# A change to a kernel

A Trainium2 kernel in raw Bass. Each change is traced through the code before it is run; then its result is given, and at the end why.

## The inputs

From the reference program:

~~~python
kernel_name = 'mk_decoder_postln_d1_seqx_r8_5c6ec9'
~~~

The reference program's inputs, by name, type and shape:

~~~text
x: float32 [16, 64, 256]
ctx_1024: float32 [16, 64, 128]
L0_attn_Wq: float32 [256, 256]
L0_attn_Wk: float32 [256, 256]
L0_attn_Wv: float32 [256, 256]
L0_attn_Wo: float32 [256, 256]
L0_attn_Wbeta: float32 [256, 16]
L0_attn_ln_w: float32 [16, 16]
L0_attn_ln_b: float32 [16, 16]
L0_attn_Wg1: float32 [256, 16]
L0_attn_Wg2: float32 [16, 256]
L0_attn_norm_w: float32 [256]
L0_xattn_Wq: float32 [256, 2048]
L0_xattn_Wk: float32 [128, 2048]
L0_xattn_Wv: float32 [128, 2048]
L0_xattn_Wo: float32 [2048, 256]
L0_xattn_gq: float32 [128]
L0_xattn_gk: float32 [128]
L0_ffn_w_gate_up: float32 [1408, 256]
L0_ffn_w_down: float32 [256, 704]
~~~

## The kernel

This version passes the check below. Parts that the changes do not touch are left out, as marked.

~~~python
from contextlib import ExitStack
import concourse.bass as bass
from concourse import mybir
F32 = mybir.dt.float32
BF16 = mybir.dt.bfloat16
ALU = mybir.AluOpType
ACT = mybir.ActivationFunctionType
AX = mybir.AxisListType
P = 128
B, T, D = 16, 64, 256
H, DH, C = 16, 16, 16
NCH = T // C
KT = D // P
XH, XD, CD = 16, 128, 128
FF = 704
NT = B * T // P
CW = KT * B * C
G = KT * B
# ... lines 19 to 21 left out
FP = FF // 2
ROUND = 12582912.0
TTT_EPS, RMS_EPS, LN_EPS, Q_EPS = 1e-6, 1e-5, 1e-5, 1e-8
BANK = 512
GW = 2 * C + 32
# ... lines 27 to 29 left out
def decoder_block(nc, x, ctx_in, Wq, Wk, Wv, Wo, Wbeta, ln_w, ln_b, Wg1, Wg2, norm_w,
                  XWq, XWk, XWv, XWo, gq, gk, w1_in, w2_in, out):
    stack = ExitStack()
    with stack:
        slab_words = 53200
        stack.enter_context(nc.sbuf_tensor("slab", [P, slab_words], F32))
        base = nc.sbuf_base - slab_words * 4
        cursor = [0]
        at_of = {}
        def place(name, words, dtype=F32, parts=P, over=None):
            n = words if dtype == F32 else words * 2
            if over:
                at_of[name] = at_of[over]
                return nc.alloc_sbuf_tensor_at(name, [parts, n], dtype, offset=base + at_of[over] * 4)
            at_of[name] = cursor[0]
            t = nc.alloc_sbuf_tensor_at(name, [parts, n], dtype, offset=base + cursor[0] * 4)
            cursor[0] += (words + 7) // 8 * 8
            assert cursor[0] <= slab_words, (name, cursor[0])
            return t
        ident = place("ident", P)
        ident_b = place("ident_b", P // 2, BF16)
        ones = place("ones", P)
        mask_h = place("mask_h", 32)
        tri = place("tri", C)
        eps_t = place("eps_t", 8)
        mhalf = place("mhalf", 16)
        gqs = place("gqs", 8)
        gks = place("gks", 8)
        ctx2 = place("ctx2", B * CD)
        mvo = place("mvo", XH * D)
        w1t = place("w1t", KT * FF, BF16)
        w2t = place("w2t", NK2 * D // 2, BF16)
        s1 = place("s1", 2 * FF)
        s2 = place("s2", D)
        wo = place("wo", KT * D)
        ogt = place("ogt", KT * B * T)
        kt_at = cursor[0]
        kt = place("kt", XH * B * T)
        after_kt = cursor[0]
        cursor[0] = kt_at
        w1n = place("w1n", NW1 * D)
        w1q = place("w1q", NW1 * D // 2, BF16)
        w2n = place("w2n", KT * FF)
        xwv = place("xwv", XH * XD)
        xwo = place("xwo", XH * D)
        assert cursor[0] <= kt_at + 6 * XH * P
        cursor[0] = kt_at + 6 * XH * P
        xt = place("xt", KT * B * T)
        xwvt = place("xwvt", XH * CD)
        assert cursor[0] <= after_kt
        cursor[0] = at_of["ctx2"] + G * (C + 32)
        ksq3 = place("ksq3", BANK)
        assert cursor[0] <= at_of["mvo"]
        cursor[0] = after_kt
        ak = place("ak", G * (C + 32), over="ctx2")
        ttt_at = cursor[0]
        kq = place("kq", NCH * G * 2 * C)
        xn = place("xn", NT * D, over="kq")
        xwk = place("xwk", XH * XD)
        ctxt = place("ctxt", B * T)
        krow = place("krow", BANK, over="ctxt")
# ... lines 91 to 96 stand in the diff
        wR, wb, w2R = (place(n, KT * 32) for n in ("wR", "wb", "w2R"))
        nwc = place("nwc", KT * 32)
        chain_at = cursor[0]
        kR = place("kR", NCH * CW)
        tmp1 = place("tmp1", NCH * CW, over="ogt")
        wk, wq, wv = (place(n, KT * D) for n in ("wk", "wq", "wv"))
        wbeta = place("wbeta", KT * H)
        wbg = place("wbg", KT * P)
        wg1 = place("wg1", KT * DH)
        wg2 = place("wg2", D)
        bgt = place("bgt", B * T)
        ss = place("ss", NCH * G)
        sd = place("sd", NCH * G)
        diag = place("diag", NW1 * P)
        w2q = place("w2q", KT * FF // 2, BF16)
        prelim_end = cursor[0]
        cursor[0] = chain_at
        khR, sq, gwx, xh = (place(n, w) for n, w in (("khR", CW), ("sq", CW), ("gwx", 2 * CW), ("xh", CW)))
        gw, gx = gwx[:, 0:CW], gwx[:, CW:2 * CW]
        dd = place("dd", CW, over="khR")
        uR = place("uR", CW, over="sq")
        us_ = place("us_", CW, over="gwx")
        ub = place("ub", 2 * CW)
        st = place("st", 2 * CW)
        sup = place("sup", CW)
        m12 = place("m12", 2 * G)
        m1, m2 = m12[:, 0:G], m12[:, G:2 * G]
        vs, sdc, rs, rn = (place(n, G) for n in ("vs", "sdc", "rs", "rn"))
        qhR, osq, oR = (place(n, CW) for n in ("qhR", "osq", "oR"))
        ovs, osd, ors = (place(n, G) for n in ("ovs", "osd", "ors"))
        cursor[0] = max(cursor[0], prelim_end)
        kb = place("kb", 2 * CW)
        wsc = place("wsc", 16)
        winv = place("winv", 16)
        ksq0, ksq1 = (place(n, BANK) for n in ("ksq0", "ksq1"))
        cursor[0] = at_of["ors"] + G
        ksq2 = place("ksq2", BANK)
        assert cursor[0] <= at_of["kb"]
        ksq = (ksq0, ksq1, ksq2, ksq3)
        cursor[0] = at_of["wR"]
        rr = place("rr", D)
        assert cursor[0] <= chain_at
        cursor[0] = chain_at
        qt = place("qt", XH * P)
        pr = place("pr", 2 * XH * T)
        assert cursor[0] <= at_of["sup"]
# ... lines 143 to 151 left out
        cursor[0] = at_of["kq"] + NT * D
        x1t = place("x1t", 2 * KT * P)
        qsq = place("qsq", 2 * BANK)
        qsum = place("qsum", 2 * P)
        rw = place("rw", D)
        assert cursor[0] <= at_of["xwk"]
        cxp = place("cxp", XH * P)
        gs = place("gs", FF)
        assert cursor[0] <= at_of["pR"]
        xwq = []
        for n, at in enumerate((at_of["pR"], at_of["qbR"], at_of["sgR"], at_of["pR"] + KT * BANK)):
            cursor[0] = at
            xwq.append(place("xwq%d" % n, KT * BANK))
        cursor[0] = at_of["qbR"] + KT * BANK
        us = place("us", FF)
        assert cursor[0] <= at_of["sgR"]
        cursor[0] = at_of["sgR"] + KT * BANK
# ... lines 169 to 171 left out
        assert cursor[0] <= at_of["wR"]
        ps = stack.enter_context(nc.psum_tensor("ps", [P, 8 * BANK], F32))
        def bank(n, w=BANK, at=0):
            return ps[:, n * BANK + at:n * BANK + at + w]
# ... lines 176 to 178 left out
        def sem(name):
            if name not in sems:
                sems[name] = stack.enter_context(nc.semaphore(name))
            return sems[name]
        def groups(ap, w):
            return ap.rearrange("p (g w) -> p g w", w=w)
# ... lines 185 to 192 left out
        def mask_of(h):
            return mask_h[:, h * C:h * C + 1]
        kq_g = kq[:, :].rearrange("p (g t s) -> p t g s", t=2, s=C)
        def kq_half(t, c, hh):
            return kq_g[:, t, (c * KT + hh) * B:(c * KT + hh + 1) * B]
        def chunk_half(t, c, hh):
            return groups(t[:, (c * KT + hh) * B * C:(c * KT + hh + 1) * B * C], C)
        def feature_half(t, hh):
            return t[:, :].rearrange("p (c a b s) -> p a c b s", c=NCH, a=KT, b=B)[:, hh]
        EARLY = (slice(0, 2), slice(2, NT))
        def of_tiles(t, w, part):
            n = CW // KT // NT // w
            return t[:, 0:KT * NT * n * w].rearrange("p (a g w) -> p a g w", a=KT, w=w)[:, :, part.start * n:part.stop * n]
        def sums_of(t, part):
            return t[:, 0:G].rearrange("p (a g) -> p a g", a=KT)[:, :, 2 * part.start:2 * part.stop]
# ... lines 208 to 290 left out
        def _(sp):
# ... lines 292 to 321 left out
            def roots_to_rows(half):
# ... lines 323 to 328 left out
                sp.dma_start(kinv[:, half * T:(half + 1) * T], kroot[half].rearrange("b h t -> (b h) t")).then_inc(sem("k_roots_in"), 16)
            def scales_out(half):
                sp.wait_ge(sem("k_inverted"), 1)
                sp.dma_start(kscale[half * B // 2:(half + 1) * B // 2, :].rearrange("b (h t) -> (b h) t", t=T),
                             kinv[:, half * T:(half + 1) * T]).then_inc(sem("k_scales_out"), 16)
# ... lines 334 to 340 left out
            def load_xwq(qn):
                load(xwq[qn][:, :].rearrange("p (k n) -> p k n", k=KT),
                     XWq[:, qn * BANK:(qn + 1) * BANK].rearrange("(k p) n -> p k n", p=P), "xwq%d" % qn)
# ... lines 344 to 359 left out
            scales_out(1)
            o = out.rearrange("b t d -> (b t) d")
            for i in range(NT + 3):
                if i >= 3:
                    t = i - 3
                    sp.wait_ge(sem("x3_ready"), t + 1)
                    sp.dma_start(o[t * P:(t + 1) * P, :], x3[:, (t % 2) * D:(t % 2 + 1) * D]).then_inc(sem("stored%d" % (t % 2)), 16)
                if i + 2 < NT:
                    scale_rows(i + 2)
            sp.wait_ge(sem("stored0"), 16 * (NT // 2))
            sp.wait_ge(sem("stored1"), 16 * (NT // 2))
        @block.tensor
        def _(pe):
            mm = nc.tensor.matmul
            def wait(pair):
                pe.wait_ge(*pair)
            def open_job(kind, *key):
                n = index_of[(kind, key)]
                if n >= 8:
                    wait(emptied_by(bank_left(n)))
                return job_banks[n]
            def done(ins):
                ins.then_inc(sem("job_done"), 1)
            def tiles(h):
                for g in range(h * B, (h + 1) * B):
                    for j in range(4):
                        yield g, j, slice(32 * j, 32 * j + 32)
            def scores_ttt(c, h):
                if h == 0:
                    pe.wait_ge(sem("kb_ready"), 2 * (c + 1))
                    if c >= 1:
                        pe.wait_ge(sem("at_ready"), c)
                for g, j, part in tiles(h):
                    col = ((c * G + g) * 2 + 1) * C
# ... lines 394 to 405 stand in the diff
                pe.wait_ge(sem("kbr_ready"), c + 1)
                pe.wait_ge(sem("ub_ready"), 4 * (2 * c + h + 1))
                w = C + 32 if c < NCH - 1 else C
                for g, j, part in tiles(h):
                    last = mm(ps[part, g * GW + C:g * GW + C + w], ub[part, g * 32:(g + 1) * 32],
                              ak[part, g * (C + 32):g * (C + 32) + w],
                              start=c == 0 and g % (BANK // GW) == 0, stop=True, skip_group_check=True)
                last.then_inc(sem("mg_done"), 1)
            pe.wait_ge(sem("consts"), 2)
            for n in range(4):
                half, kt_ = n // 2, n % 2
                if kt_ == 0:
                    pe.wait_ge(sem("ld_x%d" % half), 64)
                bk = open_job("xt", n)
                for t in range(4):
                    i = half * 4 + t
                    last = nc.tensor.transpose(bank(bk, P, t * P), xn[:, i * D + kt_ * P:i * D + (kt_ + 1) * P], ident[:, :])
                done(last)
            def projected(kind, w, hh, half):
                bk = open_job(kind, hh, half)
                for k in range(KT):
                    last = mm(bank(bk), w[:, k * D + hh * P:k * D + (hh + 1) * P],
                              xt[:, k * B * T + half * BANK:k * B * T + (half + 1) * BANK], start=k == 0, stop=k == KT - 1)
                done(last)
            pe.wait_ge(sem("ld_wk"), 16)
            for half in range(2):
                wait(emptied_by(2 * half))
                wait(emptied_by(2 * half + 1))
                for hh in range(KT):
                    projected("k", wk, hh, half)
            for kind, w in (("q", wq), ("v", wv)):
                pe.wait_ge(sem("ld_w" + kind), 16)
                for hh in range(KT):
                    for half in range(2):
                        projected(kind, w, hh, half)
            pe.wait_ge(sem("wbg_ready"), 2 * KT)
            for half in range(2):
                bk = open_job("beta", half)
                for k in range(KT):
                    last = mm(bank(bk), wbg[:, k * P:(k + 1) * P],
                              xt[:, k * B * T + half * BANK:k * B * T + (half + 1) * BANK], start=k == 0, stop=k == KT - 1)
                done(last)
            pe.wait_ge(sem("ld_ctx"), 32)
            for n in range(2):
                bk = open_job("ctxt", n)
                for t in range(8):
                    b = n * 8 + t
                    last = nc.tensor.transpose(bank(bk, T, t * T), ctx2[0:T, b * CD:(b + 1) * CD], ident[0:T, 0:T])
# ... lines 454 to 456 left out
            for hh in range(KT):
                for half in range(2):
                    bk = open_job("gate", hh, half)
                    done(mm(bank(bk), wg2[:, hh * P:(hh + 1) * P], bgt[:, half * BANK:(half + 1) * BANK], start=True, stop=True))
            pe.wait_ge(sem("ld_xwv"), 16)
            for n in range(4):
                bk = open_job("xwvt", n)
                for t in range(4):
                    h = n * 4 + t
                    last = nc.tensor.transpose(bank(bk, P, t * P), xwv[:, h * XD:(h + 1) * XD], ident[:, :])
# ... lines 467 to 470 left out
            for n in range(3):
                bk = open_job("s1", n)
                w = min(BANK, NW1 * P - n * BANK)
                last = mm(bank(bk, w), ones[:, :], diag[:, n * BANK:n * BANK + w], start=True, stop=True)
# ... lines 475 to 477 left out
            for n in range(4):
                k, part = n // 2, n % 2
                bk = open_job("w1t", n)
                o = bank(bk).bitcast(BF16)
                lo, hi = (0, 6) if part == 0 else (6, NW1)
# ... lines 483 to 487 left out
            for n in range(8):
                bk = open_job("mvo", n)
                for t in range(2):
                    h = n * 2 + t
                    last = mm(bank(bk, D, t * D), xwvt[:, h * CD:(h + 1) * CD], xwo[:, h * D:(h + 1) * D], start=True, stop=True)
# ... lines 493 to 499 left out
            done(mm(bank(bk, D), ones[:, :], diag[:, 0:D], start=True, stop=True))
# ... lines 501 to 513 left out
            def warm(bk, n):
                for _ in range(n):
                    mm(bank(bk), ident_b[:, :], w1t[:, 0:BANK], start=True, stop=True)
            def key_sum(n):
# ... lines 518 to 521 left out
                mm(bank(5)[rows, :], onehot[:, at:at + 32], ksq[n % 4][:, :], start=h < 2, stop=h >= XH - 2).then_inc(sem("k_summed"), 1)
            def key_unit(n):
                if n == 0:
                    pe.wait_ge(sem("ld_xwk"), 16)
                if n < NKU:
# ... lines 527 to 529 left out
                    mm(bank(6 + n % 2), xwk[:, h * XD:(h + 1) * XD], ctxt[:, half * BANK:(half + 1) * BANK], start=True, stop=True)\
# ... lines 531 to 575 left out
            def q_quarter(i, qn):
# ... lines 577 to 584 left out
                for t in range(4):
                    for k in range(KT):
                        last = mm(bank(n % 2, P, t * P), xwq[qn][:, k * BANK + t * P:k * BANK + (t + 1) * P],
# ... lines 588 to 594 left out
            def square_sums(i, half):
                bk = open_tp("qsum", i, half)
                for j in range(2):
                    n = 4 * i + 2 * half + j
                    pe.wait_ge(sem("q_squared"), n + 1)
                    for t in range(4):
                        last = mm(ps[32 * t:32 * t + 32, bk * BANK:bk * BANK + P], onehot[:, 31 - j:63 - j],
                                  qsq[:, j * BANK + t * P:j * BANK + (t + 1) * P], start=j == 0, stop=j == 1)
                last.then_inc(sem("tp_done"), 1)
            def sums_by_token(i):
                pe.wait_ge(sem("tp_evac"), tp_of[("qsum", i, 1)] + 1)
                bk = open_tp("qss", i)
                pick = ident[:, :].rearrange("p (t r) -> p r t", t=4)[:, 0:2, :]
                for half in range(2):
                    last = mm(bank(bk, XH // 2, half * XH // 2), qsum[:, half * P:(half + 1) * P], pick, start=True, stop=True)
                last.then_inc(sem("tp_done"), 1)
            def p_transpose(i):
                pe.wait_ge(sem("p_ready"), i + 1)
                for n in range(2):
                    bk = open_tp("pt", i, n)
                    for t in range(4):
                        col = (i % 2) * XH * T + (n * 4 + t) * P
                        last = nc.tensor.transpose(bank(bk, P, t * P), pr[:, col:col + P], ident[:, :])
                    last.then_inc(sem("tp_done"), 1)
            def scores(i, heads):
# ... lines 620 to 622 left out
                for h in heads:
                    for b2 in range(2):
                        last = mm(ps[b2 * T:(b2 + 1) * T, 4 * BANK + h * T:4 * BANK + (h + 1) * T],
# ... lines 626 to 629 left out
            def context_sum(i, n):
# ... lines 631 to 638 left out
                turn_done(mm(bank(bk), ctx2[rows, b * CD:(b + 1) * CD],
                             pt[rows, :].rearrange("p (h q) -> p h q", q=P)[:, :, b2 * T:(b2 + 1) * T], start=True, stop=True))
            def attention_out(i, heads):
                for h in heads:
# ... lines 643 to 645 left out
                    last = mm(bank(turn_banks[turn_of[("y", i, 0)]], D), context_of(i)[:, h * P:(h + 1) * P],
# ... lines 647 to 656 left out
            def gate_up(i, pieces):
                pe.wait_ge(sem("tp_evac"), tp_of[("xqt", i, 0)] + 1)
                for n in pieces:
                    bk = open_turn("gu", i, n)
                    col = (n % 2) * FF + (n // 2) * FP
                    for k in range(KT):
                        last = mm(bank(bk, FP), xqt[:, k * P:(k + 1) * P], w1t[:, k * 2 * FF + col:k * 2 * FF + col + FP],
# ... lines 664 to 673 left out
            def ffn_down(i):
                pe.wait_ge(sem("tp_evac"), tp_of[("hqt", i, 0)] + 1)
                bk = open_turn("down", i)
                for k in range(NK2):
                    w = P if k < NK2 - 1 else FFL
                    last = mm(bank(bk, D), hqt[0:w, k * P:(k + 1) * P], w2t[0:w, k * D:(k + 1) * D], start=k == 0, stop=k == NK2 - 1)
                turn_done(last)
            def ttt_out(i):
                pe.wait_ge(sem("o_feat"), NCH if i < 2 else NCH + 1)
                bk = open_turn("wo", i)
                for k in range(KT):
                    last = mm(bank(bk, D), ogt[:, k * B * T + i * P:k * B * T + (i + 1) * P], wo[:, k * D:(k + 1) * D],
                              start=k == 0, stop=k == KT - 1)
                turn_done(last)
            def x1_transpose(i):
                pe.wait_ge(sem("x1_ready"), i + 1)
                bk = open_tp("x1t", i, 0)
                for k in range(KT):
                    last = nc.tensor.transpose(bank(bk, P, k * P), xn[:, i * D + k * P:i * D + (k + 1) * P], ident[:, :])
# ... lines 693 to 796 left out
        def _(act):
# ... lines 798 to 816 left out
            for hh in range(KT):
                for half in range(2):
                    bk = job_at("q", hh, half)
                    o = kq[:, :].rearrange("p (c a b t s) -> p c a t b s", c=NCH, a=KT, b=B, t=2)
                    for c in range(2):
                        ins = A(o[:, half * 2 + c, hh, 1], bank(bk, CW // 2, c * (CW // 2)).rearrange("p (b s) -> p b s", s=C), ACT.Silu)
                    emptied(ins)
            act.wait_ge(sem("k_sumsq"), 1)
            act.wait_ge(sem("consts"), 2)
            A(sd[:, :], ss[:, :], ACT.Sqrt, bias=eps_t[:, 0:1], scale=1.0).then_inc(sem("k_root"), 1)
            def chunk_halves(t, hh, half):
                return t[:, half * 2 * CW:(half + 1) * 2 * CW].rearrange("p (c a w) -> p c a w", c=2, a=KT)[:, :, hh]
            act.wait_ge(sem("wb_ready"), 2)
            for hh in range(KT):
                for half in range(2):
                    bk = job_at("v", hh, half)
                    emptied(A(chunk_halves(qbR, hh, half), bank(bk).rearrange("p (c w) -> p c w", c=2), ACT.Identity,
                              bias=wb[:, 3 * KT + hh:3 * KT + hh + 1], scale=wb[:, 2 * KT + hh:2 * KT + hh + 1]))
            for half in range(2):
                bk = job_at("beta", half)
                A(bgt[:, half * BANK:(half + 1) * BANK], bank(bk), ACT.Copy).then_inc(sem("bg_copied"), 1)
            for half in range(2):
                bk = job_at("beta", half)
                emptied(A(tmp1[:, half * BANK:(half + 1) * BANK], bank(bk), ACT.Sigmoid))
            for n in range(2):
                bk = job_at("ctxt", n)
                emptied(A(ctxt[:, n * BANK:(n + 1) * BANK], bank(bk), ACT.Copy))
            def k_blocks(c):
                if c >= 1:
                    act.wait_ge(sem("a_done"), 2 * c)
                    act.wait_ge(sem("kbr_ready"), c)
                for h in range(2):
                    A(kb[:, :].rearrange("p (g h s) -> p h g s", h=2, s=C)[:, h], kq_g[:, 0, c * G:(c + 1) * G],
                      ACT.Copy, scale=mask_of(h)).then_inc(sem("kb_ready"), 1)
            act.wait_ge(sem("ld_gain"), 32)
            act.wait_ge(sem("ld_nw"), 16 * KT)
            act.wait_ge(sem("ld_wo"), 16)
            for k in range(KT):
                A(wo[:, k * D:(k + 1) * D], wo[:, k * D:(k + 1) * D], ACT.Copy, scale=nwc[:, k:k + 1]).then_inc(sem("wo_scaled"), 1)
# ... lines 856 to 862 stand in the diff
            for hh in range(KT):
                for half in range(2):
                    bk = job_at("gate", hh, half)
                    emptied(A(chunk_halves(tmp1, hh, half), bank(bk).rearrange("p (c w) -> p c w", c=2), ACT.Sigmoid))
            for n in range(4):
                bk = job_at("xwvt", n)
                emptied(A(xwvt[:, n * BANK:(n + 1) * BANK], bank(bk), ACT.Copy))
            for n in range(3):
                bk = job_at("s1", n)
                w = min(BANK, NW1 * P - n * BANK)
                emptied(A(s1[:, n * BANK:n * BANK + w], bank(bk, w), ACT.Copy))
            for n in range(4):
                bk = job_at("w1t", n)
                k, part = n // 2, n % 2
                lo, hi = (0, 6) if part == 0 else (6, NW1)
                emptied(A(w1t[:, (k * NW1 + lo) * P:(k * NW1 + hi) * P], bank(bk).bitcast(BF16)[:, 0:(hi - lo) * P], ACT.Copy))
            k_blocks(1)
            for n in range(8):
                bk = job_at("mvo", n)
                emptied(A(mvo[:, n * BANK:(n + 1) * BANK], bank(bk), ACT.Copy))
            bk = job_at("s2", 0)
            emptied(A(s2[:, :], bank(bk, D), ACT.Copy))
            bk = job_at("w2t", 0)
            emptied(A(w2t[:, 0:3 * D], bank(bk).bitcast(BF16)[:, 0:3 * D], ACT.Copy))
            bk = job_at("w2t", 1)
            A(w2t[:, 3 * D:5 * D], bank(bk).bitcast(BF16)[:, 0:2 * D], ACT.Copy)
            emptied(A(w2t[0:FFL, 5 * D:6 * D], bank(bk)[0:FFL, :].bitcast(BF16)[:, 2 * D:3 * D], ACT.Copy))
            act.wait_ge(sem("q_terms"), KT * NCH)
            for hh in range(KT):
                o = feature_half(tmp1, hh)
                A(o, o, ACT.Copy, scale=wb[:, hh:hh + 1]).then_inc(sem("g_scaled"), 1)
            def key_unit(n):
                if n < NKU:
# ... lines 896 to 908 left out
            def state_root(c, h):
                own = slice(h * B, (h + 1) * B)
                root_of(vs[:, own], sdc[:, own], "vs_ready", 2 * (c - 1) + h + 1, "sd_ready")
# ... lines 912 to 919 left out
            def last_root(n):
                part = EARLY[n // 2]
                act.wait_ge(sem("last_sums"), n + 1)
                A(sums_of(sdc, part), sums_of(vs, part), ACT.Sqrt, bias=eps_t[:, 0:1], scale=1.0 / DH).then_inc(sem("last_sd"), 1)
# ... lines 924 to 961 left out
            def q_copy(i, qn):
# ... lines 963 to 966 left out
                A(qt[:, qn * BANK:(qn + 1) * BANK], bank(n % 2), ACT.Copy).then_inc(sem("q_copied"), 1)
            def q_square(i, qn):
# ... lines 969 to 972 left out
                A(qsq[:, (n % 2) * BANK:(n % 2 + 1) * BANK], bank(n % 2), ACT.Square).then_inc(sem("q_squared"), 1)
# ... lines 974 to 976 left out
            def tp_out(kind, i, n=0):
# ... lines 978 to 989 left out
                elif kind == "pt":
                    ins = A(pt[:, n * BANK:(n + 1) * BANK], src, ACT.Copy)
# ... lines 992 to 1104 left out
            tp_out("hqt", LT)
            norm_root(3 * NT)
        @block.vector
        def _(dve):
            V = nc.vector
            steps = [0]
            def step(ins):
                steps[0] += 1
                ins.then_inc(sem("dve_step"), 1)
                dve.wait_ge(sem("dve_step"), steps[0])
            def emptied(ins):
                ins.then_inc(sem("prep_dve"), 1)
            def job_at(kind, *key):
                n = index_of[(kind, key)]
                dve.wait_ge(sem("job_done"), n + 1)
                return job_banks[n]
            ffn_weights = {"w1": (w1n, NW1, D, w1q, slice(0, NW1)), "w2": (w2n, KT, FF, w2q, slice(NW1, NW1 + KT))}
            def weights_scale(name):
                src, n, w, q, at = ffn_weights[name]
                dve.wait_ge(sem("ld_" + name), 16)
                step(V.tensor_reduce(winv[:, at], groups(src[:, 0:n * w], w), AX.X, ALU.max, apply_absolute_value=True))
                step(V.tensor_scalar(wsc[:, at], winv[:, at], 1.0 / 127.0, Q_EPS, ALU.mult, ALU.max))
                V.reciprocal(winv[:, at], wsc[:, at]).then_inc(sem(name + "_scale"), 1)
            def weights_rounded(name):
                src, n, w, q, at = ffn_weights[name]
                dve.wait_ge(sem(name + "_scaled"), 1)
                V.tensor_scalar(q[:, 0:n * w], src[:, 0:n * w], ROUND, ROUND, ALU.add, ALU.subtract).then_inc(sem(name + "q_ready"), 1)
            for n in range(1, 4, 2):
                bk = job_at("xt", n)
                half, k = n // 2, n % 2
                o = xt[:, k * B * T:(k + 1) * B * T].rearrange("p (c b s) -> p b c s", c=NCH, b=B)[:, :, half * 2:half * 2 + 2]
                emptied(V.tensor_copy(o, bank(bk).rearrange("p (b c s) -> p b c s", b=B, c=2)))
            def row_major(t, hh, half):
# ... lines 1138 to 1143 stand in the diff
                    bk = job_at("k", hh, half)
                    emptied(V.transpose(row_major(kR, hh, half), bank(bk).rearrange("p (c w) -> p c w", c=2)))
            nk = sum(1 for j in jobs[:index_of[("k", (1, 1))] + 1] if j[2] == "dve")
            dve.wait_ge(sem("prep_dve"), nk)
            step(V.tensor_tensor(tmp1[:, :], kR[:, :], kR[:, :], ALU.mult))
            V.tensor_reduce(ss[:, :], groups(tmp1[:, :], DH), AX.X, ALU.add).then_inc(sem("k_sumsq"), 1)
            dve.wait_ge(sem("ld_wb"), 16)
            dve.wait_ge(sem("ld_wg"), 16)
            for k in range(KT):
                o = wbg[:, k * P:(k + 1) * P].rearrange("p (m r a) -> p m r a", r=DH // KT, a=KT)
                V.tensor_copy(o, wbeta[:, k * H:(k + 1) * H].rearrange("p (a m o) -> p m o a", a=KT, o=1)
                              .broadcast_to([P, H // KT, DH // KT, KT])).then_inc(sem("wbg_ready"), 1)
                dve.wait_ge(sem("wbg_ready"), 2 * k + 1)
                V.tensor_copy(o[:, :, 1], wg1[:, k * DH:(k + 1) * DH].rearrange("p (m a) -> p m a", a=KT)).then_inc(sem("wbg_ready"), 1)
            dve.wait_ge(sem("k_sumsq"), 1)
            weights_scale("w1")
            weights_scale("w2")
            dve.wait_ge(sem("k_root"), 1)
            step(V.reciprocal(ss[:, :], sd[:, :]))
            V.tensor_tensor(groups(kR[:, :], DH), groups(kR[:, :], DH), spread(ss[:, :], NCH * G, DH), ALU.mult)\
                .then_inc(sem("k_rows"), 1)
            dve.wait_ge(sem("k_rows"), 1)
            V.transpose(kq_g[:, 0], kR[:, :]).then_inc(sem("k_feat"), 1)
            dve.wait_ge(sem("prep_act"), emptied_by(index_of[("beta", (1,))])[1])
            V.transpose(sgR[:, 0:B * T], tmp1[:, 0:B * T]).then_inc(sem("tmp_free"), 1)
            dve.wait_ge(sem("tmp_free"), 1)
            step(V.tensor_scalar(negeta[:, :].rearrange("p (c a m) -> p c a m", c=NCH, a=KT),
                                 sgR[:, 0:B * T].rearrange("p (c m d) -> p c d m", c=NCH, d=DH)[:, :, 0:KT], -2.0, None, ALU.mult))
            weights_rounded("w1")
            dve.wait_ge(sem("prep_act"), emptied_by(index_of[("v", (1, 1))])[1])
            dve.wait_ge(sem("k_feat"), 1)
            def p_rows(c):
                for hh in range(KT):
                    o = chunk_half(qbR, c, hh)
                    V.scalar_tensor_tensor(out=o, in0=kq_half(0, c, hh), scalar=wb[:, hh:hh + 1], in1=o,
                                           op0=ALU.mult, op1=ALU.add).then_inc(sem("p_feat"), 1)
                dve.wait_ge(sem("p_feat"), KT * (c + 1))
                own = slice(c * CW, (c + 1) * CW)
                V.transpose(pR[:, own], qbR[:, own]).then_inc(sem("p_rows"), 1)
            p_rows(0)
            ak_g = groups(ak[:, :], C + 32)
            def kb_rows(c):
# ... lines 1186 to 1190 left out
                V.transpose(ak_g[:, :, C:C + 32], groups(kb[:, :], 32)).then_inc(sem("kbr_ready"), 1)
            def a_masked(c):
                dve.wait_ge(sem("a_done"), 2 * (c + 1))
                m = tri[:, :].rearrange("p (o s) -> p o s", o=1).broadcast_to([P, G, C])
                V.tensor_tensor(ak_g[:, :, 0:C], groups(bank(4), C), m, ALU.mult).then_inc(sem("at_ready"), 1)
            def half_bank(h, lo, hi):
                return ps[:, h * B * GW:(h + 1) * B * GW].rearrange("p (g w) -> p g w", w=GW)[:, :, lo:hi]
            def half_of(t, h, w):
                return groups(t[:, h * B * w:(h + 1) * B * w], w)
            def half(t, h, w=CW // 2):
                return t[:, h * w:(h + 1) * w]
            def state_read(c, h):
                dve.wait_ge(sem("kh_done"), 2 * (c - 1) + h + 1)
                step(V.transpose(half_of(khR, h, C), half_bank(h, 0, C)))
                step(V.tensor_tensor(half(sq, h), half(khR, h), half(khR, h), ALU.mult))
                V.tensor_reduce(half(vs, h, B), groups(half(sq, h), DH), AX.X, ALU.add).then_inc(sem("vs_ready"), 1)
            def chain(c, h):
                at = c * CW + h * CW // 2
                p = pR[:, at:at + CW // 2]
                ne = negeta[:, c * G + h * B:c * G + (h + 1) * B]
                gwx_h = half(gwx, h, CW)
                gw, gx = gwx_h[:, 0:CW // 2], gwx_h[:, CW // 2:CW]
                m12_h = half(m12, h, G)
                m1, m2 = m12_h[:, 0:B], m12_h[:, B:G]
# ... lines 1215 to 1217 left out
                step(V.tensor_tensor(groups(x, DH), groups(half(khR, h), DH), spread(r, B, DH), ALU.mult))
                step(V.tensor_tensor(groups(gw, 32), groups(x, 32), half_feature(w2R, h), ALU.mult))
                dve.wait_ge(sem("p_rows"), c + 1)
                step(V.tensor_tensor(gw, gw, p, ALU.add))
                step(V.tensor_tensor(gx, gw, x, ALU.mult))
                V.tensor_tensor(n, r, ne, ALU.mult)
                step(V.tensor_reduce(m12_h, groups(gwx_h, DH), AX.X, ALU.add))
                step(V.scalar_tensor_tensor(out=groups(d, DH), in0=spread(m1, B, DH), scalar=-1.0 / DH,
                                            in1=groups(gw, DH), op0=ALU.mult, op1=ALU.add))
                step(V.tensor_tensor(groups(gx, DH), groups(x, DH), spread(m2, B, DH), ALU.mult))
                step(V.scalar_tensor_tensor(out=d, in0=gx, scalar=-1.0 / DH, in1=d, op0=ALU.mult, op1=ALU.add))
                step(V.tensor_tensor(groups(u, DH), groups(d, DH), spread(n, B, DH), ALU.mult))
                V.stream_shuffle(usw, u, [(n + C) % 32 for n in range(32)]).then_inc(sem("u_swapped"), 1)
# ... lines 1231 to 1246 left out
                return steps[0]
            def first_chains():
                def p_half(h):
                    return groups(half(pR[:, 0:CW], h), DH)
                dve.wait_ge(sem("p_rows"), 1)
                dve.wait_ge(sem("job_done"), index_of[("gate", (1, 1))] + 1)
                n = both_halves(lambda h: V.tensor_reduce(m12[:, h * G:h * G + B], p_half(h), AX.X, ALU.add))
                both_halves(lambda h: V.tensor_scalar(half(rn, h, B), negeta[:, h * B:(h + 1) * B], TTT_EPS ** -0.5, None, ALU.mult))
                dve.wait_ge(sem("dve_step"), n)
                n = both_halves(lambda h: V.scalar_tensor_tensor(out=groups(half(dd, h), DH), in0=spread(m12[:, h * G:h * G + B], B, DH),
                                                                 scalar=-1.0 / DH, in1=p_half(h), op0=ALU.mult, op1=ALU.add))
                dve.wait_ge(sem("dve_step"), n)
                n = both_halves(lambda h: V.tensor_tensor(groups(half(uR, h), DH), groups(half(dd, h), DH),
                                                          spread(half(rn, h, B), B, DH), ALU.mult))
                dve.wait_ge(sem("dve_step"), n)
                for h in range(2):
                    V.stream_shuffle(half(us_, h), half(uR, h), [(n + C) % 32 for n in range(32)]).then_inc(sem("u_swapped"), 1)
                for h in range(2):
                    u_blocks(0, h)
            def output_terms():
                dve.wait_ge(sem("prep_act"), emptied_by(index_of[("gate", (1, 1))])[1])
                for hh in range(KT):
                    for c in range(NCH):
                        V.scalar_tensor_tensor(out=chunk_half(sgR, c, hh), in0=kq_half(1, c, hh), scalar=wb[:, KT + hh:KT + hh + 1],
                                               in1=chunk_half(tmp1, c, hh), op0=ALU.add, op1=ALU.mult).then_inc(sem("q_terms"), 1)
                dve.wait_ge(sem("q_terms"), KT * NCH)
                V.transpose(qbR[:, :], sgR[:, :]).then_inc(sem("out_terms"), 1)
            def gate_terms():
                dve.wait_ge(sem("g_scaled"), KT)
                dve.wait_ge(sem("out_terms"), 1)
                V.transpose(sgR[:, :], tmp1[:, :]).then_inc(sem("out_terms"), 1)
            def after_own_terms(c, h):
                dve.wait_ge(sem("mg_done"), 2 * c + h + 1)
                V.transpose(half_of(qhR, h, C), half_bank(h, C, 2 * C)).then_inc(sem("qh_read"), 1)
# ... lines 1281 to 1292 stand in the diff
            def output_inverse(n):
                dve.wait_ge(sem("osd_ready"), n)
                V.reciprocal(ors[:, :], osd[:, :]).then_inc(sem("ors_ready"), 1)
                dve.wait_ge(sem("ors_ready"), n)
            def mean_square(x):
                step(V.tensor_tensor(osq[:, :], x, x, ALU.mult))
                V.tensor_reduce(ovs[:, :], groups(osq[:, :], DH), AX.X, ALU.add).then_inc(sem("ovs_ready"), 1)
            def out_normed():
                step(V.tensor_tensor(groups(oR[:, :], DH), groups(qhR[:, :], DH), spread(ors[:, :], G, DH), ALU.mult))
            def out_gated(c):
                own = slice(c * CW, (c + 1) * CW)
                dve.wait_ge(sem("out_terms"), 2)
                step(V.tensor_tensor(oR[:, :], oR[:, :], sgR[:, own], ALU.mult))
                V.tensor_tensor(oR[:, :], oR[:, :], qbR[:, own], ALU.add).then_inc(sem("og_ready"), 1)
                dve.wait_ge(sem("og_ready"), c + 1)
            def out_c(c):
                step(V.tensor_tensor(groups(oR[:, :], DH), groups(oR[:, :], DH), spread(ors[:, :], G, DH), ALU.mult))
                o = ogt[:, :].rearrange("p (a b c s) -> p c a b s", a=KT, b=B, c=NCH)[:, c]
                V.transpose(o, oR[:, :]).then_inc(sem("o_feat"), 1)
            def key_scales():
                dve.wait_ge(sem("k_roots_in"), 32)
                V.reciprocal(kinv[:, :], kinv[:, :]).then_inc(sem("k_inverted"), 1)
            kb_rows(0)
            weights_rounded("w2")
            a_masked(0)
            first_chains()
            for c in range(1, NCH):
                p_rows(c)
            output_terms()
            after_own_terms(0, 0)
            gate_terms()
            after_own_terms(0, 1)
            for c in range(1, NCH):
# ... lines 1326 to 1345 left out
            def last_square(src, n):
                part = EARLY[n // 2]
                x = of_tiles(src, DH, part)
                step(V.tensor_tensor(of_tiles(xh, DH, part), x, x, ALU.mult))
                V.tensor_reduce(sums_of(vs, part), of_tiles(xh, DH, part), AX.X, ALU.add).then_inc(sem("last_sums"), 1)
            def last_scale(src, n):
                part = EARLY[n // 2]
                dve.wait_ge(sem("last_sd"), n + 1)
                step(V.reciprocal(sums_of(rs, part), sums_of(sdc, part)))
                r = sums_of(rs, part)
                r = r.rearrange("p a (g o) -> p a g o", o=1).broadcast_to([P, KT, r.shape[2], DH])
                step(V.tensor_tensor(of_tiles(sup, DH, part), of_tiles(src, DH, part), r, ALU.mult))
            def last_gate(n):
                part, own = EARLY[n // 2], slice((NCH - 1) * CW, NCH * CW)
                o = of_tiles(sup, 32, part)
                dve.wait_ge(sem("out_terms"), 2)
                step(V.tensor_tensor(o, o, of_tiles(sgR[:, own], 32, part), ALU.mult))
                step(V.tensor_tensor(o, o, of_tiles(qbR[:, own], 32, part), ALU.add))
            def last_out(n):
                part = EARLY[n // 2]
                o = ogt[:, :].rearrange("p (a b c s) -> p c a b s", a=KT, b=B, c=NCH)[:, NCH - 1, :, 2 * part.start:2 * part.stop]
                V.transpose(o, of_tiles(sup, 32, part)).then_inc(sem("o_feat"), 1)
# ... lines 1368 to 1372 left out
            last_square(sup, 1)
            output_inverse(2 * NCH - 2)
            out_c(NCH - 2)
            last_scale(sup, 1)
# ... lines 1377 to 1396 left out
            def absmax(src, col=0):
                return V.tensor_reduce(am[:, col:col + 1], src, AX.X, ALU.max, apply_absolute_value=True)
            def rounded(dst, src, scale_to, col=0):
                step(V.tensor_scalar(scale_to, am[:, col:col + 1], 1.0 / 127.0, Q_EPS, ALU.mult, ALU.max))
                step(V.reciprocal(inv[:, col:col + 1], scale_to))
                step(V.tensor_scalar(dst[0], src, inv[:, col:col + 1], ROUND, ALU.mult, ALU.add))
# ... lines 1403 to 1408 left out
            def x3_stats(t):
                step(V.scalar_tensor_tensor(out=rr[:, :], in0=yd[:, :], scalar=sh_of(t), in1=x2[:, (t % 3) * D:(t % 3 + 1) * D],
                                            op0=ALU.mult, op1=ALU.add))
# ... lines 1412 to 1437 left out
            def scores_out(i):
                z = z_of(i)
                s = ps[:, 4 * BANK:6 * BANK]
# ... lines 1441 to 1446 left out
                step(V.tensor_reduce(mx[:, :], groups(z, T), AX.X, ALU.max))
                V.tensor_tensor(groups(z, T), groups(z, T), spread(mx[:, :], XH, T), ALU.subtract).then_inc(sem("s_shifted"), 1)
            def scores_normed(i):
# ... lines 1450 to 1454 left out
                V.tensor_tensor(groups(z, T), groups(z, T), spread(rq[:, :], XH, T), ALU.mult).then_inc(sem("z_ready"), 1)
            def p_sums(i):
                dve.wait_ge(sem("e_ready"), i + 1)
                step(V.tensor_reduce(sm[:, :], groups(z_of(i), T), AX.X, ALU.add))
                V.reciprocal(rsm[:, :], sm[:, :]).then_inc(sem("rsm_ready"), 1)
            def p_normed(i):
                z = z_of(i)
                dve.wait_ge(sem("rsm_ready"), i + 1)
                V.tensor_tensor(groups(z, T), groups(z, T), spread(rsm[:, :], XH, T), ALU.mult).then_inc(sem("p_ready"), 1)
            def y_stats(t):
                bk = turn("y", t)
                freed(V.tensor_tensor(rr[:, :], bank(bk, D), xn[:, t * D:(t + 1) * D], ALU.add), "y", t)
# ... lines 1467 to 1476 left out
            for i, cur, prev, last2, last3, nxt, nxt2 in pipeline():
                if i == 0:
                    last_scale(qhR, 2)
                    last_gate(2)
                    last_square(sup, 3)
                    last_scale(sup, 3)
                    last_out(2)
                    key_scales()
                if nxt2:
                    bk = turn("wo", i + 2)
                    freed(V.tensor_tensor(rw[:, :], bank(bk, D), xn[:, (i + 2) * D:(i + 3) * D], ALU.add), "wo", i + 2)
# ... lines 1488 to 1560 left out
        def _(pool):
            GP = nc.gpsimd
            steps = [0]
            def step(ins):
                steps[0] += 1
                ins.then_inc(sem("pool_step"), 1)
                pool.wait_ge(sem("pool_step"), steps[0])
            GP.memset(wg2[:, :], 0.0).then_inc(sem("wg2_zero"), 1)
            GP.memset(ident[:, :], 0.0)
# ... lines 1570 to 1574 left out
            for m in (ident, ident_b):
                GP.affine_select(out=m[:, :], in_=m[:, :], compare_op=ALU.not_equal, fill=1.0, base=0,
                                 pattern=[[-1, P]], channel_multiplier=1).then_inc(sem("consts"), 1)
            step(GP.memset(kb[:, 0:2 * P], 1.0))
            o = kb[:, 0:P].rearrange("p (j h s) -> p j h s", j=4, h=2)
            step(GP.affine_select(out=o, in_=o, compare_op=ALU.is_ge, fill=0.0, base=0,
                                  pattern=[[-32, 4], [-16, 2], [0, C]], channel_multiplier=1))
            step(GP.affine_select(out=o, in_=o, compare_op=ALU.is_ge, fill=0.0, base=C - 1,
                                  pattern=[[32, 4], [16, 2], [0, C]], channel_multiplier=-1))
            o = kb[:, P:2 * P].rearrange("p (m c) -> p m c", c=C)
            step(GP.affine_select(out=o, in_=o, compare_op=ALU.is_ge, fill=0.0, base=0,
                                  pattern=[[-16, 8], [0, C]], channel_multiplier=1))
            step(GP.affine_select(out=o, in_=o, compare_op=ALU.is_ge, fill=0.0, base=0,
                                  pattern=[[16, 8], [1, C]], channel_multiplier=-1))
# ... lines 1589 to 1594 left out
            idb = ident[:, :].rearrange("p (o w) -> p o w", o=1)
            pool.wait_ge(sem("w1_scale"), 1)
            GP.tensor_tensor(groups(w1n[:, :], D), groups(w1n[:, :], D), spread(winv[:, 0:NW1], NW1, D), ALU.mult)\
                .then_inc(sem("w1_scaled"), 1)
            GP.tensor_tensor(groups(diag[:, :], P), idb.broadcast_to([P, NW1, P]), spread(wsc[:, 0:NW1], NW1, P), ALU.mult)\
                .then_inc(sem("diag_ready"), 1)
            pool.wait_ge(sem("w2_scale"), 1)
            GP.tensor_tensor(groups(w2n[:, :], FF), groups(w2n[:, :], FF), spread(winv[:, NW1:NW1 + KT], KT, FF), ALU.mult)\
                .then_inc(sem("w2_scaled"), 1)
            pool.wait_ge(sem("job_done"), index_of[("s1", (2,))] + 1)
            GP.tensor_tensor(groups(diag[:, 0:D], P), idb.broadcast_to([P, KT, P]), spread(wsc[:, NW1:NW1 + KT], KT, P), ALU.mult)\
                .then_inc(sem("diag_ready"), 1)
            norms = [0]
            def inverse_root():
                norms[0] += 1
                pool.wait_ge(sem("var_ready"), norms[0])
                step(GP.tensor_scalar(rstd[:, 1:2], mv[:, 1:2], LN_EPS, None, ALU.add))
                GP.tensor_tensor(rstd[:, 0:1], rstd[:, 1:2], mhalf[:, 0:1], ALU.pow).then_inc(sem("rstd_ready"), 1)
            pool.wait_ge(sem("o_feat"), NCH)
            for i, cur, prev, last2, last3, nxt, nxt2 in pipeline():
# ... lines 1615 to 1620 left out
                if cur and i > 0:
                    z = pr[:, (i % 2) * XH * T:(i % 2 + 1) * XH * T]
                    pool.wait_ge(sem("tp_evac"), tp_of[("qss", i, 0)] + 1)
                    step(GP.tensor_scalar(rq[:, :], qraw_ss[:, :], 1.0 / XD, RMS_EPS, ALU.mult, ALU.add))
                    GP.tensor_tensor(rq[:, :], rq[:, :], mhalf[:, :], ALU.pow).then_inc(sem("rq_ready"), 1)
                if cur and i > 0:
                    pool.wait_ge(sem("rq_ready"), i + 1)
                    pool.wait_ge(sem("s_shifted"), i + 1)
                    GP.tensor_tensor(groups(z, T), groups(z, T), spread(rq[:, :], XH, T), ALU.mult).then_inc(sem("z_ready"), 1)
                    pool.wait_ge(sem("rsm_ready"), i + 1)
                    GP.tensor_tensor(groups(z, T), groups(z, T), spread(rsm[:, :], XH, T), ALU.mult).then_inc(sem("p_ready"), 1)
# ... lines 1632 to 1660 left out
~~~

## The check

Each version is built for the chip and then run in the instruction-level simulator with its race detector on. The run must end, and the outputs must be finite and agree with the reference within bounds. A version can fail by a data race, a semaphore race, a deadlock, NaN or inf, wrong values, a read of memory that it has not written, or a refusal by the build. The simulator fills memory that was never written with NaN and refuses most reads of bytes that still belong to an earlier tile.

## Change 1, to the kernel above

~~~diff
--- before.py
+++ after.py
@@ -91,6 +91,9 @@
         pR = place("pR", NCH * CW)
         onehot = place("onehot", 64)
         kinv = place("kinv", P)
+        idt = place("idt", 32, over="kinv")
+        idt_at = at_of["idt"] - at_of["kq"]
+        kqi = place("kqi", 2 * idt_at, over="kq")
         qbR = place("qbR", NCH * CW)
         sgR = place("sgR", NCH * CW)
         negeta = place("negeta", NCH * G)
@@ -394,12 +397,21 @@
                     last = mm(ps[part, 4 * BANK + g * C:4 * BANK + (g + 1) * C], kb[part, g * 32:(g + 1) * 32],
                               kq[part, col:col + C], start=True, stop=True)
                 last.then_inc(sem("a_done"), 1)
+            def with_identity(part, col):
+                gap = idt_at - col
+                return kqi[part, col:col + 2 * gap].rearrange("p (t x) -> p t x", x=gap)[:, :, 0:32]
             def state_products(c, h):
+                if c == 1 and h == 0:
+                    pe.wait_ge(sem("masks"), 3)
                 pe.wait_ge(sem("s_ready"), 2 * (c - 1) + h + 1)
                 for g, j, part in tiles(h):
                     col = (c * G + g) * 2 * C
-                    last = mm(ps[part, g * GW:g * GW + 2 * C], st[part, g * 32:(g + 1) * 32],
-                              kq[part, col:col + 2 * C], start=g % (BANK // GW) == 0, stop=False, skip_group_check=True)
+                    if c < NCH - 1:
+                        out, moving = ps[part, g * GW:(g + 1) * GW], with_identity(part, col)
+                    else:
+                        out, moving = ps[part, g * GW:g * GW + 2 * C], kq[part, col:col + 2 * C]
+                    last = mm(out, st[part, g * 32:(g + 1) * 32], moving, start=g % (BANK // GW) == 0, stop=False,
+                              skip_group_check=True)
                 last.then_inc(sem("kh_done"), 1)
             def own_terms(c, h):
                 pe.wait_ge(sem("at_ready"), c + 1)
@@ -856,7 +868,7 @@
             A(gks[:, 1:2], gks[:, 0:1], ACT.Copy, scale=gqs[:, 0:1]).then_inc(sem("gains"), 1)
             act.wait_ge(sem("gains"), 1)
             act.wait_ge(sem("consts"), 2)
-            act.wait_ge(sem("masks"), 2)
+            act.wait_ge(sem("masks"), 3)
             act.wait_ge(sem("k_feat"), 1)
             k_blocks(0)
             act.wait_ge(sem("tmp_free"), 1)
@@ -1138,6 +1150,8 @@
                 return t[:, half * 2 * CW:(half + 1) * 2 * CW].rearrange("p (c a w) -> p c a w", c=2, a=KT)[:, :, hh]
             dve.wait_ge(sem("mask_parts"), 1)
             V.tensor_reduce(mask_h[:, :], kb[:, 0:P].rearrange("p (j w) -> p w j", w=32), AX.X, ALU.add).then_inc(sem("masks"), 1)
+            dve.wait_ge(sem("consts"), 2)
+            V.tensor_reduce(idt[:, :], ident[:, :].rearrange("p (j w) -> p w j", w=32), AX.X, ALU.add).then_inc(sem("masks"), 1)
             V.tensor_reduce(tri[:, :], kb[:, P:2 * P].rearrange("p (j w) -> p w j", w=C), AX.X, ALU.add).then_inc(sem("masks"), 1)
             for half in range(2):
                 for hh in range(KT):
@@ -1281,12 +1295,7 @@
                 if c < NCH - 1:
                     own = slice(h * CW, (h + 1) * CW)
                     dve.wait_ge(sem("qh_read"), 2 * c + h + 1)
-                    if c == 0:
-                        V.transpose(groups(st[:, own], 32), half_bank(h, 2 * C, GW)).then_inc(sem("s_ready"), 1)
-                    else:
-                        step(V.transpose(groups(sup[:, :], 32), half_bank(h, 2 * C, GW)))
-                        V.tensor_tensor(st[:, own], st[:, own], sup[:, :], ALU.add).then_inc(sem("s_ready"), 1)
-                        dve.wait_ge(sem("s_ready"), 2 * c + h + 1)
+                    V.transpose(groups(st[:, own], 32), half_bank(h, 2 * C, GW)).then_inc(sem("s_ready"), 1)
             def output_sums(n):
                 dve.wait_ge(sem("o_squared"), n)
                 V.tensor_reduce(ovs[:, :], groups(osq[:, :], DH), AX.X, ALU.add).then_inc(sem("ovs_ready"), 1)
~~~

### Trace

1. The hunks in order:
   - Placement: `idt` (32 words) over `kinv`, and `kqi`, a wide alias over `kq`.
   - PE: `with_identity`, a `masks` wait at c=1, h=0, and for c<3 a 64-column moving operand with output `ps[part, g*GW:(g+1)*GW]`.
   - ACT: the wait on `masks` goes from 2 to 3.
   - DVE prep: a wait on `consts`, then a reduce of `ident` into `idt` that increments `masks`.
   - DVE `after_own_terms`: the `sup` transpose, the add and the `s_ready` wait are removed. Every chunk below 3 now transposes straight into `st`.

2. Does `kqi` reach the right bytes? G=32, CW=512 and `kq` is 4*32*32=4096 words. `xn` and `krow` are overlays and take no cursor. From `kq`: 4096 + `xwk` 2048 + `ctxt` 1024 + `pR` 2048 + `onehot` 64 = 9280, so `idt_at`=9280 and `kqi` has 18560 words.
   `kq` starts at 408 (constants) + 2048 + 4096 + 1408 + 768 + 1408 + 256 + 512 + 2048 + 16384 = 29336, taking NK2=6 as the `w2t` copies up to 6*D imply. The end is 47896, below 53200. The alias stays in the slab.

3. Does the view select the right columns? For c=1, g=0: col=1024, gap=8256, slice 1024:17536, viewed as 2 by 8256, first 32 of each. Row t=0 gives 1024:1056, the key and query columns. Row t=1 starts at 1024+8256=9280, which is `idt`.
   For c=2, g=31: col=(64+31)*32=3040, gap=6240, end 15520, inside 18560. The step stays below 32768, and it is a free-dimension step, so dim 0 alone chooses partitions. The printed `pick` and `pt` operands are also three-dimensional moving operands with flat column counts. The output is 64 fp32 columns, and eight groups of 64 fill a bank exactly, so no matmul crosses banks.

4. Is `idt` an identity in each quadrant? `ident[:, :].rearrange("p (j w) -> p w j", w=32)` summed over j gives 1 where w = p mod 32. Each tile uses partitions 32j:32j+32, so the moving block is I. The reduce has one fp32 SBUF input and an fp32 output, which is legal.

5. Is the arithmetic the same? Before, columns 2C:GW held only the own-term increment, and `st` received its transpose by addition. Now `state_products` writes st.T @ I = st.T there, and `own_terms` adds `ub`.T times the `ak` part. The 32x32 transpose gives st plus the transposed increment, block by block, which is the old sum.
   Chunk 0 has no `state_products`; `own_terms` starts the group and `st` is the transpose alone, as before. At c=3 the old 32-column form remains, and `own_terms` uses w=C, so nothing accumulates into the unused columns.

6. Do the written-bits allow that accumulation? For h=0 the starts are at g=0 and g=8, for each j; for h=1 at g=16 and g=24. The Trainium skill's PSUM page says such a start clears the whole bank on the quadrants written. Here it comes first in its bank and quadrant, before any other group of that bank. Later groups find clear bits, overwrite and set them. `own_terms` at c>=1 has start false, so the columns it writes (C:C+48 for c<3, C:2C at c=3) all find set bits and add. Before, 2C:GW found clear bits and overwrote; now it must add, and it does.
   Row tile j writes only quadrant j, so no two row tiles meet in one quadrant.

7. Does `state_products` overwrite columns still being read? It waits on `s_ready` >= 2(c-1)+h+1. For c=1, h=0 that is 1, incremented by the transpose that reads 2C:GW of banks 0 and 1. Before that transpose DVE waits `qh_read`, so the C:2C read is finished. For c=2, h=1 the value is 4, and after chunk 1 `s_ready` totals 4. The last wait, c=3, h=1, is 6, and three chunks of two increments give 6. Counts agree.

8. Is the write into `st` safe from the matmuls that read it? `after_own_terms(c,h)` waits `mg_done` >= 2c+h+1, set by a matmul later than `state_products(c,h)` on PE. The TensorE page says matmuls complete in program order. The removed `dve.wait_ge(sem("s_ready"), ...)` guarded DVE's use of `st` and `sup`; in the printed code no DVE instruction reads `st`, and the next `st` write of that half follows PE's own `s_ready` wait. The removed `step` changes a counter that `steps[0]` recomputes, so recorded values follow. DVE lines 1326 to 1345 are left out.

9. Do the `masks` counts hold? Three DVE increments now: `mask_h`, `idt`, `tri`. ACT needs all before overwriting `kb`, and waits 3. `a_masked(0)` reads `tri` after `a_done`, which follows `kb_ready` and so ACT's wait. PE waits 3 before its first `idt` read. No printed wait keeps the value 2. The new `consts` wait of 2 matches the two affine selects; PE and ACT use 2 also. The pool makes `ident` before the mask parts, with no printed wait on DVE in between, so there is no cycle.

10. Does anything write `kinv` while `idt` is live? Its writers are the SP DMAs in `roots_to_rows`, half 0 landing on columns 0:64, which contain `idt`, and DVE's reciprocal after `k_roots_in` 32. The reciprocal is at pipeline i=0, after all chunks. The DMA's waits stand in left-out lines 323 to 328.
    The last `idt` read is `state_products(2,1)`. The roots come from key sums made on PE; `krow` lies on `ctxt[:, 0:512]`, so half 0's roots cannot be stored before all sixteen half-0 units have read it. If the sixteenth unit's sum is issued after `state_products(2,1)`, PE order plus the semaphores through ACT cover the write. The interleaving is in left-out lines 531 to 575. With 32 units spread over three chunks, about a third would precede chunk 2, which points to safe, but the printed lines do not prove it.

11. Are there other occupants of those bytes? `xwq0` ends at `pR`+1024 and `xwq3` at `pR`+2048, below `onehot`; `xwq1` starts at `qbR`, above `kinv`. `gs` is asserted to end by `pR`. The prelim buffers begin above `negeta`. Overlays in lines 143 to 151 are not visible.

12. Weighing: the algebra, view bounds, bits, counts and PSUM ordering all close. The riskiest access is PE's read of `idt` under the `kinv` DMA, which would be a data race if half-0 roots left before chunk 2's state products; `pe.wait_ge(sem("masks"), 3)` closes its first side, and the dependence of the roots on PE's later key sums probably closes the other. The forecast is a pass, with that race as the remaining doubt.

Verdict before the run: it passes the check (chance of passing: 76 in 100).

### Result

The version read memory that it had not written, or went out of bounds.

~~~text
RuntimeError: Attempt to read data for sbuf tensor kqi_85 (id: 43) accessed memory that's potentially conflicting with
  - kq_76 (line 45, 
~~~

## Trying a fix

The message refuses a read through `kqi_85` (id 43) because its bytes belong to `kq_76`; the text is cut after `line 45`, so any further owners are not shown. The keys and queries are written through `kq`, and the identity through `idt`. `with_identity` then reads both as `kqi`, first at c=1, g=0: columns 1024:1056 and 9280:9312. Valid addresses do not make that alias the owner. The line `kqi = place(...)` and its moving operand set off the fault.

Each operand must be read under the name that wrote it. Two matmuls with the same `st` supply that without a spanning tensor. Slicing the identity from `kinv` removes the second alias; columns 64:96 also avoid half 0's root DMA, which trace step 10 doubted.

~~~diff
--- before.py
+++ after.py
@@ -92,7 +92,5 @@
         onehot = place("onehot", 64)
         kinv = place("kinv", P)
-        idt = place("idt", 32, over="kinv")
-        idt_at = at_of["idt"] - at_of["kq"]
-        kqi = place("kqi", 2 * idt_at, over="kq")
+        idt = kinv[:, T:T + 32]
         qbR = place("qbR", NCH * CW)
         sgR = place("sgR", NCH * CW)
@@ -398,7 +396,4 @@
                               kq[part, col:col + C], start=True, stop=True)
                 last.then_inc(sem("a_done"), 1)
-            def with_identity(part, col):
-                gap = idt_at - col
-                return kqi[part, col:col + 2 * gap].rearrange("p (t x) -> p t x", x=gap)[:, :, 0:32]
             def state_products(c, h):
                 if c == 1 and h == 0:
@@ -407,10 +402,9 @@
                 for g, j, part in tiles(h):
                     col = (c * G + g) * 2 * C
+                    last = mm(ps[part, g * GW:g * GW + 2 * C], st[part, g * 32:(g + 1) * 32],
+                              kq[part, col:col + 2 * C], start=g % (BANK // GW) == 0, stop=False, skip_group_check=True)
                     if c < NCH - 1:
-                        out, moving = ps[part, g * GW:(g + 1) * GW], with_identity(part, col)
-                    else:
-                        out, moving = ps[part, g * GW:g * GW + 2 * C], kq[part, col:col + 2 * C]
-                    last = mm(out, st[part, g * 32:(g + 1) * 32], moving, start=g % (BANK // GW) == 0, stop=False,
-                              skip_group_check=True)
+                        last = mm(ps[part, g * GW + 2 * C:(g + 1) * GW], st[part, g * 32:(g + 1) * 32],
+                                  idt[part, :], start=False, stop=False, skip_group_check=True)
                 last.then_inc(sem("kh_done"), 1)
             def own_terms(c, h):
~~~

Each read now uses its writer's tensor. The second matmul finds clear bits after the bank's first start, writes `st.T`, and `own_terms` adds to it. `last` still carries one `kh_done` increment per half, and no slab words are added. The remaining doubts are the half 1 root DMA reaching columns 64:96, which likely follows chunk 2's reads, and left-out DVE lines that may have relied on the removed waits. A pass is likely. Chance of passing: 80 in 100.

The patched version passed the check.

The run confirms that no read is refused once `kqi` is gone; the patched version was not run on a chip. The patch cures the fault for the check. It gives up the single 64-column moving operand: for c<3 each tile of a group now takes two matmuls. Moving `idt` to columns 64:96 was not tested alone, and that half 1's root DMA comes later is a guess at left-out lines. No other printed place needs mending.

## Why change 1 failed

The deciding rule is the stated check, and the run bears it out: the simulator refuses most reads of bytes under another tensor than the one that last wrote them, this matmul's read among them. No printed instruction writes through the wide alias; `kq` is filled by `V.transpose(kq_g[:, 0], kR[:, :])` and ACT's `Silu` writes. Before the change the matmul read `kq[part, col:col + 2 * C]`, the tensor of those writes, and that protected it.

The SBUF page of the Trainium skill describes an operand as a start address with steps and counts, with no name in it, so this fault would not harm a chip (not run).

On a chip. Only the checker objects to this; by the code and the pages no harm to the result on a chip follows (not run).

The trace in hindsight. Step 2 asked "Does `kqi` reach the right bytes?" and closed with "The alias stays in the slab." Step 3 settled the columns by arithmetic. Both are right about the addresses, but neither asked under which name the bytes were written. The printed code shows it: `place` with `over` calls `nc.alloc_sbuf_tensor_at` again, producing a second tensor. Step 12 then took the closed "view bounds" for a legal read and named the wrong riskiest access.

The numbers 9280, 18560, 8256, 17536, 3040 and 15520 recount correctly. The algebra of step 5 and the counts of step 7 hold in the patched version, with the identity product as a matmul of its own.

The doubt of step 10 was not what failed. The patched version keeps `idt` inside `kinv` but off half 0's columns, so the DMA in question there is half 1's. The race detector accepted that placement.

To carry over. When an edit adds an overlapping allocation, check for each byte read through it which tensor name last wrote it, as well as whether the address arithmetic is right.
